# A change to a kernel

A Trainium2 kernel in raw Bass. Each change is traced through the code before it is run; then its result is given, and at the end why.

## The inputs

From the reference program:

~~~python
kernel_name = 'mk_gnn_ffn_d1_gnn_r8_9b7e7c'
~~~

The reference program's inputs, by name, type and shape:

~~~text
x: float32 [1250, 768]
src: int32 [21250]
dst: int32 [21250]
L0_gnn_W1: float32 [1024, 768]
L0_gnn_att_src1: float32 [8, 128]
L0_gnn_att_dst1: float32 [8, 128]
L0_gnn_b1: float32 [1024]
L0_gnn_W2: float32 [768, 1024]
L0_gnn_att_src2: float32 [1, 768]
L0_gnn_att_dst2: float32 [1, 768]
L0_gnn_b2: float32 [768]
L0_ffn_fc1_w: float32 [384, 768]
L0_ffn_fc1_b: float32 [384]
L0_ffn_fc2_w: float32 [768, 384]
L0_ffn_fc2_b: float32 [768]
L0_ffn_gate_pair: float32 [6, 2, 768]
L0_ffn_atom_in_w: float32 [5, 384, 768]
L0_ffn_atom_in_b: float32 [5, 384]
L0_ffn_atom_out_w: float32 [5, 768, 384]
L0_ffn_atom_out_b: float32 [5, 768]
L0_ffn_balance_bias: float32 [6, 2]
~~~

## The kernel

This version passes the check below. Parts that the changes do not touch are left out, as marked.

~~~python
from contextlib import ExitStack
import concourse.bass as bass
from concourse import mybir
F32 = mybir.dt.float32
F32R = mybir.dt.float32r
F16 = mybir.dt.float16
I32 = mybir.dt.int32
ACT = mybir.ActivationFunctionType
ALU = mybir.AluOpType
RMAX = bass.bass_isa.ReduceOp.max
N, D = 1250, 768
H, C = 8, 128
HC = H * C
FH = 384
NE = 21250
NP = 125
NT = N // NP
NG = NT // 2
GW = 2 * NP
CE = 125
NCH = NE // CE
NS = NCH // 2
SUB = 5
NW = NT * SUB
WD = N // NW
TRIP = 3
NTRIP = (NS + TRIP - 1) // TRIP
COLS = 2 * (NS + TRIP * NTRIP)
CLOSE = 16
KD, KC, KF = D // 128, HC // 128, FH // 128
HALF = D // 2
NCLS, NATOM = 6, 5
TOK = 32
QW = D // 4
UNIT0, PIECE = 256, 128
UNITS = [range(0, 8), range(8, NATOM * KF)]
SLOPE = 0.2
EPS = 1e-16
LN_EPS = 1e-5
NORM_EPS = 1e-12
FLOOR = -1e29
FIRST = 8 * NP
TBANK = [0, 1, 6, 7, 0]
TFREE = [0, -3, -2, -1, 1]
ATOM_SRC = [(0, 3), (0, 4), (1, 3), (1, 4), (2, 3), (2, 4)]
def ds(start, size):
    return bass.ds(start, size)
def alone(engine):
    engine.nop(nofuse=True)
def freed(engine, semaphore, value):
    if not (isinstance(value, int) and value <= 0):
        engine.wait_ge(semaphore, value)
def at(hh, k, lag):
    kk = k - lag
    return (kk // NG) % 2, kk % NG, 2 * NG * hh + kk, 2 * hh + kk // NG
def down_bank(i, j):
    return 2 if (i, j) == (NG - 1, 1) else 6
def gnn_ffn_kernel(nc, x, src_cols, dst_cols, dst_rows, W1, W1T, as1T, ad1T, b1c, W2, W2T, as2T, ad2T,
                   b2, fc1T, fc1b, fc2T, fc2b, gate_pair, atom_inT, atom_inb, atom_outT, atom_outb,
                   balance, out):
    h1_d = nc.dram_tensor("h1_scratch", (N, HC), F32).ap()
    row_d = nc.dram_tensor("src_logit_rows", (H, 2, N), F32).ap()
    lc_d = nc.dram_tensor("log_count_scratch", (N, N), F32).ap()
    ctx = ExitStack()
    with ctx:
        def sb(name, shape, dt=F32, where=ctx):
            return where.enter_context(nc.sbuf_tensor(name, shape, dt))
        def sem(name):
            return ctx.enter_context(nc.semaphore(name))
        ident = sb("ident", [128, 128])
# ... lines 71 to 73 left out
        attz = sb("attz", [C, H, 2 * H])
        watt1 = sb("watt1", [128, KD, 2 * H])
# ... lines 76 to 84 left out
        w1n_sb = sb("w1n_sb", [C, H, D], F32, w_ctx)
# ... lines 86 to 90 left out
        atom_w = [sb(f"atom_w{i}", [128, KD * FH], F32, w_ctx) for i in range(2)]
# ... lines 92 to 108 left out
        wrow1 = sb("wrow1", [2 * H, D], F32, early)
# ... lines 110 to 136 left out
        LC = sb("LC", [NP, NT, N])
        p1 = ExitStack()
# ... lines 139 to 147 left out
        var = [sb(f"var{p}", [NP, 1], F32, p1) for p in range(2)]
        rstd = [sb(f"rstd{p}", [NP, 1], F32, p1) for p in range(2)]
        nmr = [sb(f"nmr{p}", [NP, 1], F32, p1) for p in range(2)]
        pad1 = sb("pad1", [128, 150], F32, p1)
        xin = [sb(f"xin{p}", [NP, D], F32, p1) for p in range(2)]
        xn = [sb(f"xn{p}", [NP, D], F32, p1) for p in range(2)]
        w1_hi = sb("w1_hi", [128, KD, HC], F32R, p1)
        whole = ExitStack()
        w1_sb = sb("w1_sb", [128, KD, HC], F32, whole)
        whole.close()
        w1_lo = sb("w1_lo", [128, KD, HC], F32R, p1)
        xT_hi = [sb(f"xT_hi{p}", [128, KD, NP], F32R, p1) for p in range(2)]
        whole = ExitStack()
        xT = [sb(f"xT{p}", [128, KD, NP], F32, whole) for p in range(2)]
        whole.close()
        xT_lo = [sb(f"xT_lo{p}", [128, KD, NP], F32R, p1) for p in range(2)]
        h1st = [sb(f"h1st{p}", [NP, HC], F32, p1) for p in range(2)]
        rows1 = sb("rows1", [H, 2, N], F32, p1)
        tile_rows = [sb(f"tile_rows{p}", [2 * H, NP], F32, p1) for p in range(2)]
        p1.close()
        p3 = ExitStack()
        hT = sb("hT", [C, H, N], F32, p3)
        asb = [sb("asb0", [NP, 2, N], F32, p3), None]
        L = [sb(f"L{r}", [NP, N], F32, p3) for r in range(4)]
        asb[1] = sb("asb1", [NP, 2, N], F32, p3)
        nadh = [sb(f"nadh{q}", [NP, NT], F32, p3) for q in range(2)]
        mx = [sb(f"mx{q}", [NP, NT], F32, p3) for q in range(2)]
        nm = [sb(f"nm{q}", [NP, NT], F32, p3) for q in range(2)]
        den = [sb(f"den{q}", [NP, NT], F32, p3) for q in range(2)]
        dn = [sb(f"dn{q}", [NP, NT], F32, p3) for q in range(2)]
        rden = [sb(f"rden{q}", [NP, NT], F32, p3) for q in range(2)]
        h1s = [sb(f"h1s{q}", [NP, NT, C], F32, p3) for q in range(2)]
        PT = [sb(f"PT{s}", [NP, NT, GW], F32, p3) for s in range(2)]
        tmp = [sb(f"tmp{i}", [C, GW], F32, p3) for i in range(2)]
        rdb = [sb(f"rdb{i}", [C, GW], F32, p3) for i in range(2)]
        wrow2 = sb("wrow2", [2, HC], F32, p3)
        p3.close()
        p4 = ExitStack()
        x2f = [sb(f"x2f{j}", [NP, D], F32, p4) for j in range(2)]
        y5 = [sb(f"y5_{j}", [NP, D], F32, p4) for j in range(2)]
        ost = [sb(f"ost{j}", [NP, D], F32, p4) for j in range(2)]
        yT = sb("yT", [128, KD, 2, NP], F32, p4)
        gT = sb("gT", [128, KF, GW], F32, p4)
        atom_w.append(sb("atom_w2", [128, KD * FH], F32, p4))
        b2_sb = sb("b2_sb", [NP, D], F32, p4)
        pad4 = sb("pad4", [128, 90], F32, p4)
        w2_ctx = ExitStack()
        w2_hi = sb("w2_hi", [128, KC, D + 2], F32R, w2_ctx)
        w2_ctx.close()
# ... lines 197 to 211 left out
        as2c = [sb(f"as2c{p}", [NP, 1], F32, p4) for p in range(2)]
# ... lines 213 to 230 left out
        dots = sb("dots", [NCLS, 2], F32, p4)
        lg = [sb(f"lg{i}", [NCLS, 2], F32, p4) for i in range(4)]
        g1 = [sb(f"g1_{i}", [NCLS, 1], F32, p4) for i in range(6)]
        fc2b_sb = sb("fc2b_sb", [NP, D], F32, p4)
        bo = sb("bo", [NCLS, 2, D], F32, p4)
        p4.close()
        bank = [ctx.enter_context(nc.psum_tensor(f"bank{b}", [128, 512], F32)) for b in range(8)]
        consts_made = sem("consts_made")
        att1_in, att_in, w1n_in, w1_in, w2n_in, w2_in = (sem(n) for n in ("att1_in", "att_in", "w1n_in", "w1_in", "w2n_in", "w2_in"))
        ffn_in, bias_in, edges_in = sem("ffn_in"), sem("bias_in"), sem("edges_in")
        attz_set = sem("attz_set")
        wattp, watt_done = sem("wattp"), sem("watt_done")
        x_in = [sem(f"x_in{p}") for p in range(2)]
        stat_step, rstd_ready, xn_ready, xt_full, xT_ready = (
            sem(n) for n in ("stat_step", "rstd_ready", "xn_ready", "xt_full", "xT_ready"))
        logit_full, logit_rows, column_full, logit_done, h1_full, h1_out = (
            sem(n) for n in ("logit_full", "logit_rows", "column_full", "logit_done", "h1_full", "h1_out"))
        h1_stored = [sem(f"h1_stored{p}") for p in range(2)]
        rows_stored = sem("rows_stored")
# ... lines 250 to 254 left out
        cnt_full, ln_done, lc_done = (sem(n) for n in ("cnt_full", "ln_done", "lc_done"))
        lc_in = [sem(f"lc_in{t}") for t in range(NT)]
        lc_stored = [sem(f"lc_stored{p}") for p in range(2)]
        nmr_ready, asb_first, asb_last, table_in = sem("nmr_ready"), sem("asb_first"), sem("asb_last"), sem("table_in")
        head_in = [sem(f"head_in{q}") for q in range(2)]
        asb_in = [sem(f"asb_in{q}") for q in range(2)]
        nadh_done, stt_done, max_done, nm_ready = (sem(n) for n in ("nadh_done", "stt_done", "max_done", "nm_ready"))
        exp_done, tb_full, tb_evac, agg_done = (sem(n) for n in ("exp_done", "tb_full", "tb_evac", "agg_done"))
# ... lines 263 to 265 left out
        row_full, row_out = sem("row_full"), sem("row_out")
# ... lines 267 to 286 left out
        w1_hi_done, w1_lo_done, xT_lo_done = sem("w1_hi_done"), sem("w1_lo_done"), sem("xT_lo_done")
# ... lines 288 to 290 left out
        def _(sp):
            def load_x(t):
                sp.dma_start(xin[t % 2][:, :], x[t * NP:(t + 1) * NP, :]).then_inc(x_in[t % 2], 16)
            def load_next_x(t):
                sp.wait_ge(xn_ready, t - 1)
                load_x(t)
            def store_lc(t):
                sp.wait_ge(lc_done, t + 1)
                flat = lc_d.rearrange("n m -> (n m)")[t * NP * N:(t + 1) * NP * N]
                sp.dma_start(flat.rearrange("(w p r) -> p w r", w=SUB, p=NP),
                             LCw[t % 2][:, :].rearrange("p (w r) -> p w r", w=SUB)).then_inc(lc_stored[t % 2], 16)
            def load_lc(t):
                sp.wait_ge(lc_stored[t % 2], 16 * (t // 2 + 1))
                sp.dma_start(LC[:, t, :], lc_d[t * NP:(t + 1) * NP, :]).then_inc(lc_in[t], 16)
            def load_w2n(k):
                sp.dma_start(w2n_sb[:, k, :], W2[k * 128:(k + 1) * 128, :]).then_inc(w2n_in, 16)
# ... lines 307 to 316 left out
            sp.dma_start(b1_sb[:, :], b1c).then_inc(bias_in, 16)
            sp.dma_start(fc1b_sb[:, :], fc1b).then_inc(bias_in, 16)
            load_next_x(3)
            sp.wait_ge(wattp, 1)
            load_next_x(4)
            store_lc(0)
            for i in range(1, 8):
                store_lc(i)
                load_lc(i - 1)
                if i + 4 < NT:
                    load_next_x(i + 4)
                if i <= KD:
                    load_w2n(i - 1)
            def load_features(q, h):
                sp.dma_start(h1s[q][:, :, :], h1_d[:, ds(h * C, C)].rearrange("(s p) c -> p s c", p=NP)
                             ).then_inc(head_in[q], 16)
            def load_logits(q, h):
                row = row_d[ds(h, 1), :, :].rearrange("a b n -> a (b n)")
                sp.dma_start(asb[q][:, :, :].rearrange("p b n -> p (b n)"), row.to_broadcast([NP, 2 * N])
                             ).then_inc(asb_in[q], 16)
            store_lc(8)
            load_lc(7)
            sp.wait_ge(rows_stored, 16)
            sp.wait_ge(xt_full, NT)
            sp.dma_start(asb[0][:, :, 0:FIRST], row_d[0:1, :, 0:FIRST].to_broadcast([NP, 2, FIRST])
                         ).then_inc(asb_first, 16)
            store_lc(9)
            load_lc(8)
            for p in range(2):
                sp.wait_ge(h1_stored[p], 16 * NG)
            load_features(0, 0)
            load_lc(9)
            sp.wait_ge(rows_stored, 32)
            load_logits(1, 1)
            load_features(1, 1)
            with sp.Fori(0, H // 2 - 1) as hh:
                for q in range(2):
# ... lines 354 to 419 left out
        def _(pool):
# ... lines 421 to 454 left out
            pool.wait_ge(logit_rows, NT)
            pool.wait_ge(rows_stored, 16)
            pool.dma_start(row_d[:, :, FIRST:N], rows1[:, :, FIRST:N]).then_inc(rows_stored, 16)
            pool.wait_ge(rows_stored, 32)
            pool.wait_ge(xt_full, NT)
            pool.dma_start(asb[0][:, :, FIRST:N], row_d[0:1, :, FIRST:N].to_broadcast([NP, 2, N - FIRST])
                           ).then_inc(asb_last, 16)
            def load_x5(i, j):
                t = 2 * i + j
                pool.dma_start(x5[j][:, :], x[t * NP:(t + 1) * NP, :]).then_inc(x5_in[j], 16)
# ... lines 465 to 489 left out
        @block.scalar
        def _(act):
            act.wait_ge(edges_in, 48)
            act.dma_start(w1n_sb[:, :, :], W1.rearrange("(h c) d -> c h d", c=C)).then_inc(w1n_in, 16)
            act.dma_start(w1_sb[:, :, :], W1T.rearrange("(k p) n -> p k n", p=128)).then_inc(w1_in, 16)
            def normalise(t):
                p = t % 2
                act.wait_ge(nmr_ready, t + 1)
                freed(act, xt_full, t - 1)
                act.activation(xn[p][:, :], xin[p][:, :], ACT.Identity, bias=nmr[p][:, 0:1],
                               scale=rstd[p][:, 0:1]).then_inc(xn_ready, 1)
            def rows_turned(t):
                p = t % 2
                act.wait_ge(xt_full, t + 1)
                freed(act, h1_full, t - 1)
                act.copy(xT[p][:, 0:4, :], bank[3][:, 0:4 * NP].rearrange("p (k n) -> p k n", k=4))
                act.copy(xT[p][:, 4:6, :], bank[4][:, 0:2 * NP].rearrange("p (k n) -> p k n", k=2))
                act.copy(xT_hi[p][:, 0:4, :], bank[3][:, 0:4 * NP].rearrange("p (k n) -> p k n", k=4))
                act.copy(xT_hi[p][:, 4:6, :], bank[4][:, 0:2 * NP].rearrange("p (k n) -> p k n", k=2)
                         ).then_inc(xT_ready, 1)
            def log_counts(t):
                act.wait_ge(cnt_full, t + 1)
                freed(act, lc_stored[t % 2], 16 * (t // 2))
                for b in range(3):
                    c0, c1 = b * 2 * GW, min((b + 1) * 2 * GW, SUB * GW)
                    last = act.activation(LCw[t % 2][:, c0:c1], bank[b][0:NP, 0:c1 - c0], ACT.Ln,
                                          bias=tiny[:, 0:1], scale=2.0)
                last.then_inc(ln_done, 1)
            def features_out(t):
                act.wait_ge(h1_full, t + 1)
                freed(act, h1_stored[t % 2], 16 * (t // 2))
                for half in range(2):
                    c = act.copy(h1st[t % 2][:, half * 512:(half + 1) * 512], bank[6 + half][0:NP, :])
                c.then_inc(h1_out, 1)
            def store_h1(t):
                act.wait_ge(h1_out, t + 1)
                act.dma_start(h1_d[t * NP:(t + 1) * NP, :], h1st[t % 2][:, :]).then_inc(h1_stored[t % 2], 16)
            act.wait_ge(consts_made, 4)
            act.activation(nmr[0][:, :], tiny[:, :], ACT.Ln, bias=tiny[:, 0:1], scale=2.0).then_inc(table_in, 1)
            normalise(0)
            rows_turned(0)
            normalise(1)
            rows_turned(1)
            log_counts(0)
            act.wait_ge(w1_in, 16)
            for k in range(KD):
                act.copy(w1_hi[:, k, :], w1_sb[:, k, :]).then_inc(w1_hi_done, 1)
            normalise(2)
            log_counts(1)
            for i in range(1, NT):
                features_out(i - 1)
                if i + 1 < NT:
                    log_counts(i + 1)
                store_h1(i - 1)
# ... lines 544 to 585 left out
            def relu(hh, k, first=False, last=False):
# ... lines 587 to 589 left out
                q, g, n, h = at(hh, k, lag)
                if first and k == lag:
                    act.wait_ge(bias_in, 16 * 2)
                    for p in range(2):
                        act.wait_ge(lc_stored[p], 16 * NG)
                act.wait_ge(mul_done, n + 1)
                act.activation(hT[:, ds(h, 1), g * GW:(g + 1) * GW].rearrange("c h n -> c (h n)"),
                               tmp[(k - lag) % 2][:, :], ACT.Relu, bias=b1_sb[:, ds(h, 1)], scale=1.0
                               ).then_inc(relu_done, 1)
            def step(hh, k, **at_end):
                evac(hh, k, **at_end)
                rdb_copy(hh, k, **at_end)
                if not (at_end.get("first") and k == 0):
                    exp(hh, k, **at_end)
                relu(hh, k, **at_end)
# ... lines 605 to 624 left out
            def tile_of_hT(p, i):
                freed(act, h2_full, 2 * i + (p - 1))
                act.copy(h1Tt_hi[p][:, :, :], hT[:, :, ds((2 * i + p) * NP, NP)]).then_inc(tile_ready, 1)
            def h2_out(p, i):
                act.wait_ge(h2_full, 2 * i + (p + 1))
                act.copy(h2[:, ds(2 * i + p, 1), 0:HALF].rearrange("p t n -> p (t n)"),
                         bank[2 * p][0:NP, 0:HALF]).then_inc(h2a_done, 1)
# ... lines 632 to 700 left out
        def _(pe):
            def spans_turned():
                pe.wait_ge(consts_made, 2)
                pe.wait_ge(span_step, 5)
                pe.transpose(bank[7][0:2 * NW, 0:NS], vv[:, :], ident[0:NS, 0:NS]).then_inc(span_turned, 1)
                pe.wait_ge(span_step, 6)
                pe.transpose(bank[7][0:1, 128:128 + 2 * NW], vm[:, :], ident[0:2 * NW, 0:2 * NW]
                             ).then_inc(span_turned, 1)
            def count_edges(t):
                trips = pe.value_load(plan[0:1, NT + t:NT + t + 1], min_val=1, max_val=32 * NT * NTRIP + 31)
                count = (trips & 31).with_bounds(min_val=1, max_val=NTRIP)
                before = (trips >> 5).with_bounds(min_val=0, max_val=NT * NTRIP)
                freed(pe, ln_done, t)
                if t == NT - 1:
                    pe.wait_ge(ln_done, NT - 1)
                for b, width in enumerate((2 * GW, 2 * GW, GW)):
                    pe.matmul(bank[b][0:NP, 0:width], zeros16[:, 0:NP],
                              iota2[:, :, :].rearrange("p r j -> p (r j)")[:, 0:width],
                              start=True, stop=False, skip_group_check=True)
                with pe.Fori(0, count) as c:
                    for w in range(SUB):
                        pe.wait_ge(hot_ready[w], before + c + 1)
                        for q in range(TRIP):
                            for j in range(2):
                                mm = pe.matmul(bank[w // 2][0:NP, (w % 2) * GW:(w % 2 + 1) * GW], hotk[w][:, q, :, j],
                                               hotr[w][:, q, :, j], start=False, stop=False, skip_group_check=True)
                        mm.then_inc(hot_used[w], 1)
                for b in range(3):
                    mm = pe.matmul(bank[b][0:NP, 0:CLOSE], zeros16[:, 0:NP],
                                   iota2[:, :, :].rearrange("p r j -> p (r j)")[:, 0:CLOSE],
                                   start=False, stop=True, skip_group_check=True)
                mm.then_inc(cnt_full, 1)
            def turn(t):
                pe.wait_ge(xn_ready, t + 1)
                freed(pe, xT_ready, t)
                for k in range(KD):
                    b, c = (3, k) if k < 4 else (4, k - 4)
                    mm = pe.transpose(bank[b][:, c * NP:(c + 1) * NP], xn[t % 2][:, k * 128:(k + 1) * 128],
                                      ident[0:NP, 0:NP])
                mm.then_inc(xt_full, 1)
            def logit_products(t):
                pe.wait_ge(xT_ready, t + 1)
                freed(pe, logit_done, t)
                for k in range(KD):
                    mm = pe.matmul(bank[5][0:2 * H, 0:NP], watt1[:, k, :], xT[t % 2][:, k, :],
                                   start=(k == 0), stop=(k == KD - 1))
                mm.then_inc(logit_full, 1)
            def logit_columns(t):
                pe.wait_ge(logit_rows, t + 1)
                alone(pe)
                pe.transpose(bank[5][0:NP, 128:128 + 2 * H], tile_rows[t % 2][:, :], ident[0:2 * H, 0:2 * H]
                             ).then_inc(column_full, 1)
            def products(t):
                freed(pe, h1_out, t)
                for part, (rows, weights) in enumerate(((xT_hi, w1_hi), (xT_hi, w1_lo), (xT_lo, w1_hi))):
                    if part == 2:
                        pe.wait_ge(xT_lo_done, t + 1)
                    for half in range(2):
                        for k in range(KD):
                            if t == 0 and half == 0 and part < 2:
                                pe.wait_ge((w1_hi_done, w1_lo_done)[part], k + 1)
                            mm = pe.matmul(bank[6 + half][0:NP, :], rows[t % 2][:, k, :],
                                           weights[:, k, half * 512:(half + 1) * 512],
                                           start=(part == 0 and k == 0), stop=(part == 2 and k == KD - 1))
                    if part == 1:
                        logit_columns(t)
                mm.then_inc(h1_full, 1)
            spans_turned()
            turn(0)
            pe.wait_ge(consts_made, 14)
            pe.wait_ge(plan_ready, 1)
            count_edges(0)
            turn(1)
            pe.wait_ge(w1n_in, 16)
            pe.wait_ge(attz_set, 3)
            for h in range(H):
                for c in range(4):
                    mm = pe.matmul(bank[6][32 * c:32 * c + 2 * H, 0:QW], attz[:, h, :], w1n_sb[:, h, c * QW:(c + 1) * QW],
                                   start=(h == 0), stop=(h == H - 1))
            mm.then_inc(wattp, 1)
            count_edges(1)
            pe.wait_ge(watt_done, 1)
            for k in range(KD):
                mm = pe.transpose(bank[5][:, 2 * H * k:2 * H * (k + 1)], wrow1[:, k * 128:(k + 1) * 128],
                                  ident[0:2 * H, 0:2 * H])
            mm.then_inc(wattp, 1)
            pe.wait_ge(watt_done, 2)
            for i in range(NT):
                logit_products(i)
                if 1 <= i < NT - 1:
                    turn(i + 1)
                products(i)
                if i + 2 < NT:
# ... lines 794 to 802 left out
            def turn_bank(hh, k, b, first=False, last=False):
                lag = 1
                if (first and k < lag) or (last and k - lag >= 2 * NG):
                    return
                q, g, n, h = at(hh, k, lag)
                if b == 0:
                    pe.wait_ge(exp_done, n + 1)
                if not (first and k == lag and b < 4):
                    pe.wait_ge(tb_evac, NG * n + TFREE[b])
                for s in range(2):
                    for j in range(2):
                        mm = pe.transpose(bank[TBANK[b]][0:NP, (2 * s + j) * NP:(2 * s + j + 1) * NP],
                                          L[(2 * (k - lag) + j) % 4][:, (2 * b + s) * NP:(2 * b + s + 1) * NP],
                                          ident[0:NP, 0:NP])
                mm.then_inc(tb_full, 1)
            def aggregate(hh, k, b, first=False, last=False):
                lag = 2
                if (first and k < lag) or (last and k - lag >= 2 * NG):
                    return
                q, g, n, h = at(hh, k, lag)
                if b == 0:
                    pe.wait_ge(tb_evac, NG * n + NG)
                    if g == 0:
                        pe.wait_ge(head_in[q], 16 * (hh + 1))
                    if not (first and k - lag < 2):
                        pe.wait_ge(mul_done, n + -1)
                for s in range(2 * b, 2 * b + 2):
                    mm = pe.matmul(bank[2 + (k - lag) % 2][:, 0:GW], h1s[q][:, s, :], PT[(k - lag) % 2][:, s, :],
                                   start=(s == 0), stop=(s == NT - 1))
                if b == 4:
                    mm.then_inc(agg_done, 1)
            def spread(hh, k, first=False, last=False):
# ... lines 835 to 840 left out
                    pe.wait_ge(rdb_ready, n + -1)
                for j in range(2):
                    t = 2 * g + j
                    mm = pe.matmul(bank[4 + (k - lag) % 2][:, j * NP:(j + 1) * NP],
                                   rden[q][:, t:t + 1].to_broadcast([NP, C]), ident[0:NP, 0:NP],
                                   start=True, stop=True)
                mm.then_inc(rdb_full, 1)
            def step(hh, k, **at_end):
                for b in range(4):
                    turn_bank(hh, k, b, **at_end)
                spread(hh, k, **at_end)
                aggregate(hh, k, 0, **at_end)
                turn_bank(hh, k, 4, **at_end)
                for b in range(1, 5):
                    aggregate(hh, k, b, **at_end)
            pe.wait_ge(h1_out, NT)
            pe.wait_ge(ln_done, NT)
            for k in range(2 * NG):
                if k == 2:
# ... lines 860 to 875 left out
            def second_features(p, i):
                pe.wait_ge(tile_ready, 2 * i + (p + 1))
                freed(pe, h2a_done, 2 * i + (p - 1))
                freed(pe, h2b_done, 2 * i + (p - 1))
                for part, (rows, weights, split) in enumerate(((h1Tt_hi, w2_hi, w2_hi_done), (h1Tt_hi, w2_lo, w2_lo_done),
                                                               (h1Tt_lo, w2_hi, None))):
                    if part == 2:
                        pe.wait_ge(tile_lo_done, 2 * i + (p + 1))
                    for k in range(KC):
                        if part < 2 and p == 0 and isinstance(i, int) and i == 0:
                            pe.wait_ge(split, k + 1)
                        for b, (c0, w) in enumerate(((0, HALF), (HALF, HALF + 2))):
                            mm = pe.matmul(bank[2 * p + b][0:NP, 0:w], rows[p][:, k, :], weights[:, k, c0:c0 + w],
                                           start=(part == 0 and k == 0), stop=(part == 2 and k == KC - 1))
                mm.then_inc(h2_full, 1)
            def spread_logits(p, i):
                pe.wait_ge(h2b_done, 2 * i + (p + 1))
                freed(pe, row_out, 2 * i + (p - 1))
                pe.matmul(bank[4 + p][0:NP, 0:NP], as2c[p][:, 0:1].to_broadcast([NP, NP]), ident[0:NP, 0:NP],
                          start=True, stop=True).then_inc(row_full, 1)
            second_features(0, 0)
            second_features(1, 0)
            spread_logits(0, 0)
# ... lines 899 to 1040 left out
        def _(dve):
            def statistics(t):
                p = t % 2
                dve.wait_ge(x_in[p], 16 * (t // 2 + 1))
                for b in range(2):
                    s = dve.bn_stats(stats[p][:, b, :], xin[p][:, b * HALF:(b + 1) * HALF])
                s.then_inc(stat_step, 1)
                dve.wait_ge(stat_step, 3 * t + 1)
                freed(dve, nmr_ready, t - 1)
                alone(dve)
                dve.bn_aggr(mv[p][:, :], stats[p][:, :, :]).then_inc(stat_step, 1)
                dve.wait_ge(stat_step, 3 * t + 2)
                dve.tensor_scalar(var[p][:, :], mv[p][:, 1:2], LN_EPS, None, ALU.add).then_inc(stat_step, 1)
# ... lines 1054 to 1092 left out
            def then(ins):
                planned[0] += 1
                ins.then_inc(plan_step, 1)
                dve.wait_ge(plan_step, planned[0])
# ... lines 1097 to 1116 left out
            dve.tensor_copy(plan[:, :], packed[:, :]).then_inc(plan_ready, 1)
            def local_rows(t):
                dve.tensor_scalar(g16[t % 2][:, :], gcol[:, :], -float(t * SUB * NP), None, ALU.add).then_inc(g16_set, 1)
            def one_hots(t):
                starts = dve.value_load(plan[0:1, t:t + 1], min_val=0, max_val=(NS << 15) - 1)
                trips = dve.value_load(plan[0:1, NT + t:NT + t + 1], min_val=1, max_val=32 * NT * NTRIP + 31)
                start = (starts >> 15).with_bounds(min_val=0, max_val=NS - 1)
                count = (trips & 31).with_bounds(min_val=1, max_val=NTRIP)
                before = (trips >> 5).with_bounds(min_val=0, max_val=NT * NTRIP)
                dve.wait_ge(g16_set, t + 1)
                with dve.Fori(0, count) as c:
                    for w in range(SUB):
                        away = ((starts >> (3 * w)) & 7).with_bounds(min_val=0, max_val=7)
                        pair = (start + away + TRIP * c).with_bounds(min_val=0, max_val=COLS // 2 - TRIP)
                        dve.wait_ge(hot_used[w], before + c + 1)
                        dve.tensor_tensor(hotr[w][:, :, :, :],
                                          iota2[:, 0:GW, :].unsqueeze(1).to_broadcast([CE, TRIP, GW, 2]),
                                          r16[:, ds(2 * pair, 2 * TRIP)].rearrange("p (q j) -> p q j", j=2)
                                          .unsqueeze(2).to_broadcast([CE, TRIP, GW, 2]), ALU.is_equal)
                        dve.tensor_tensor(hotk[w][:, :, :, :],
                                          iota2[:, w * NP:(w + 1) * NP, :].unsqueeze(1).to_broadcast([CE, TRIP, NP, 2]),
                                          g16[t % 2][:, ds(2 * pair, 2 * TRIP)].rearrange("p (q j) -> p q j", j=2)
                                          .unsqueeze(2).to_broadcast([CE, TRIP, NP, 2]), ALU.is_equal
                                          ).then_inc(hot_ready[w], 1)
                if t + 1 < NT:
                    local_rows(t + 1)
            def mend(t):
                dve.wait_ge(ln_done, t + 1)
                v = LCw[t % 2][:, :]
                dve.scalar_tensor_tensor(v, v, 1e30, v, ALU.mult, ALU.min).then_inc(lc_done, 1)
            def logits_out(t):
                p = t % 2
                dve.wait_ge(logit_full, t + 1)
                freed(dve, column_full, t - 1)
                dve.tensor_copy(tile_rows[p][:, :], bank[5][0:2 * H, 0:NP])
                dve.tensor_copy(rows1[:, 0, t * NP:(t + 1) * NP], bank[5][0:H, 0:NP])
                dve.tensor_scalar(rows1[:, 1, t * NP:(t + 1) * NP], bank[5][0:H, 0:NP], SLOPE, None, ALU.mult
                                  ).then_inc(logit_rows, 1)
                dve.tensor_tensor(xT_lo[p][:, :, :], xT[p][:, :, :], xT_hi[p][:, :, :].bitcast(F32), ALU.subtract
                                  ).then_inc(xT_lo_done, 1)
            def logit_columns_out(t):
                dve.wait_ge(column_full, t + 1)
                dve.tensor_scalar(nad1[:, :, t], bank[5][0:NP, 128 + H:128 + 2 * H], SLOPE - 1.0, None, ALU.mult
                                  ).then_inc(logit_done, 1)
            def wrow2_out():
                dve.wait_ge(wattp, 3)
                for p in range(2):
                    dve.wait_ge(h1_stored[p], 16 * NG)
                dve.wait_ge(rows_stored, 32)
                for c in range(4):
                    r = dve.tensor_copy(wrow2[:, c * 256:(c + 1) * 256], bank[4][32 * c:32 * c + 2, 0:256])
                r.then_inc(watt_done, 1)
            def watt2_out():
                dve.wait_ge(wattp, 4)
# ... lines 1171 to 1182 left out
            local_rows(0)
            dve.wait_ge(plan_ready, 1)
            dve.wait_ge(consts_made, 14)
            one_hots(0)
            statistics(2)
            one_hots(1)
            for k in range(KD):
                dve.wait_ge(w1_hi_done, k + 1)
                dve.tensor_tensor(w1_lo[:, k, :], w1_sb[:, k, :], w1_hi[:, k, :].bitcast(F32), ALU.subtract
                                  ).then_inc(w1_lo_done, 1)
                if k == 1:
                    dve.wait_ge(wattp, 1)
                    for c in range(4):
                        r = dve.tensor_copy(wrow1[:, c * QW:(c + 1) * QW], bank[6][32 * c:32 * c + 2 * H, 0:QW])
                    r.then_inc(watt_done, 1)
                if k == 4:
                    dve.wait_ge(wattp, 2)
                    dve.tensor_copy(watt1[:, :, :], bank[5][:, 0:2 * H * KD].rearrange("p (k c) -> p k c", k=KD)
                                    ).then_inc(watt_done, 1)
            mend(0)
            for i in range(NT):
                logits_out(i)
                if i + 3 < NT:
                    statistics(i + 3)
                if i + 2 < NT:
                    one_hots(i + 2)
                logit_columns_out(i)
                if i + 1 < NT:
                    mend(i + 1)
            dve.wait_ge(logit_done, NT)
            dve.wait_ge(h1_full, NT)
            def logits(hh, k, first=False, last=False):
                if last:
                    return
# ... lines 1217 to 1226 left out
                for j in range(2):
                    r, t = (2 * k + j) % 4, 2 * g + j
                    if not (first and k < 2):
                        dve.wait_ge(tb_full, NG * n + -NG)
                    dve.scalar_tensor_tensor(L[r][:, :], asb[q][:, 1, :], nadh[q][:, t:t + 1], asb[q][:, 0, :],
                                             ALU.add, ALU.max).then_inc(stt_done, 1)
                for j in range(2):
                    r, t = (2 * k + j) % 4, 2 * g + j
# ... lines 1235 to 1265 left out
            def step(hh, k, **at_end):
                logits(hh, k, **at_end)
                reciprocals(hh, k, **at_end)
                multiply(hh, k, **at_end)
# ... lines 1270 to 1303 left out
            def tile_row(p, i):
                row_of(bank[4 + p], 2 * i + p, (2 * i + p) * NP, NP)
# ... lines 1306 to 1469 left out
def kernel(**inputs):
# ... lines 1471 to 1503 left out
    for name, value in fed.items():
        value = np.ascontiguousarray(value)
        arrays[f"in_{name}"] = value
        args.append(nc.dram_tensor(f"in_{name}", value.shape, mybir.dt.from_np(value.dtype), kind="ExternalInput").ap())
    out = nc.dram_tensor("out_0", (N, D), F32, kind="ExternalOutput").ap()
# ... lines 1509 to 1512 left out
~~~

## The check

Each version is built for the chip and then run in the instruction-level simulator with its race detector on. The run must end, and the outputs must be finite and agree with the reference within bounds. A version can fail by a data race, a semaphore race, a deadlock, NaN or inf, wrong values, a read of memory that it has not written, or a refusal by the build. The simulator fills memory that was never written with NaN and refuses most reads of bytes that still belong to an earlier tile.

## Change 1, to the kernel above

~~~diff
--- before.py
+++ after.py
@@ -148,7 +148,6 @@
         var = [sb(f"var{p}", [NP, 1], F32, p1) for p in range(2)]
         rstd = [sb(f"rstd{p}", [NP, 1], F32, p1) for p in range(2)]
         nmr = [sb(f"nmr{p}", [NP, 1], F32, p1) for p in range(2)]
-        pad1 = sb("pad1", [128, 150], F32, p1)
         xin = [sb(f"xin{p}", [NP, D], F32, p1) for p in range(2)]
         xn = [sb(f"xn{p}", [NP, D], F32, p1) for p in range(2)]
         w1_hi = sb("w1_hi", [128, KD, HC], F32R, p1)
@@ -161,36 +160,29 @@
         xT = [sb(f"xT{p}", [128, KD, NP], F32, whole) for p in range(2)]
         whole.close()
         xT_lo = [sb(f"xT_lo{p}", [128, KD, NP], F32R, p1) for p in range(2)]
+        xT_lo_first = sb("xT_lo_first", [128, KD, NP], F32R, p1)
         h1st = [sb(f"h1st{p}", [NP, HC], F32, p1) for p in range(2)]
         rows1 = sb("rows1", [H, 2, N], F32, p1)
         tile_rows = [sb(f"tile_rows{p}", [2 * H, NP], F32, p1) for p in range(2)]
         p1.close()
         p3 = ExitStack()
-        hT = sb("hT", [C, H, N], F32, p3)
         asb = [sb("asb0", [NP, 2, N], F32, p3), None]
         L = [sb(f"L{r}", [NP, N], F32, p3) for r in range(4)]
         asb[1] = sb("asb1", [NP, 2, N], F32, p3)
+        h1s = [sb(f"h1s{q}", [NP, NT, C], F32, p3) for q in range(2)]
         nadh = [sb(f"nadh{q}", [NP, NT], F32, p3) for q in range(2)]
         mx = [sb(f"mx{q}", [NP, NT], F32, p3) for q in range(2)]
         nm = [sb(f"nm{q}", [NP, NT], F32, p3) for q in range(2)]
         den = [sb(f"den{q}", [NP, NT], F32, p3) for q in range(2)]
         dn = [sb(f"dn{q}", [NP, NT], F32, p3) for q in range(2)]
         rden = [sb(f"rden{q}", [NP, NT], F32, p3) for q in range(2)]
-        h1s = [sb(f"h1s{q}", [NP, NT, C], F32, p3) for q in range(2)]
-        PT = [sb(f"PT{s}", [NP, NT, GW], F32, p3) for s in range(2)]
         tmp = [sb(f"tmp{i}", [C, GW], F32, p3) for i in range(2)]
         rdb = [sb(f"rdb{i}", [C, GW], F32, p3) for i in range(2)]
         wrow2 = sb("wrow2", [2, HC], F32, p3)
+        PT = [sb(f"PT{s}", [NP, NT, GW], F32, p3) for s in range(2)]
+        hT = sb("hT", [C, H, N], F32, p3)
         p3.close()
         p4 = ExitStack()
-        x2f = [sb(f"x2f{j}", [NP, D], F32, p4) for j in range(2)]
-        y5 = [sb(f"y5_{j}", [NP, D], F32, p4) for j in range(2)]
-        ost = [sb(f"ost{j}", [NP, D], F32, p4) for j in range(2)]
-        yT = sb("yT", [128, KD, 2, NP], F32, p4)
-        gT = sb("gT", [128, KF, GW], F32, p4)
-        atom_w.append(sb("atom_w2", [128, KD * FH], F32, p4))
-        b2_sb = sb("b2_sb", [NP, D], F32, p4)
-        pad4 = sb("pad4", [128, 90], F32, p4)
         w2_ctx = ExitStack()
         w2_hi = sb("w2_hi", [128, KC, D + 2], F32R, w2_ctx)
         w2_ctx.close()
@@ -231,12 +223,21 @@
         dots = sb("dots", [NCLS, 2], F32, p4)
         lg = [sb(f"lg{i}", [NCLS, 2], F32, p4) for i in range(4)]
         g1 = [sb(f"g1_{i}", [NCLS, 1], F32, p4) for i in range(6)]
+        pad4 = sb("pad4", [128, 104], F32, p4)
+        x2f = [sb(f"x2f{j}", [NP, D], F32, p4) for j in range(2)]
+        y5 = [sb(f"y5_{j}", [NP, D], F32, p4) for j in range(2)]
+        ost = [sb(f"ost{j}", [NP, D], F32, p4) for j in range(2)]
+        yT = sb("yT", [128, KD, 2, NP], F32, p4)
+        gT = sb("gT", [128, KF, GW], F32, p4)
+        atom_w.append(sb("atom_w2", [128, KD * FH], F32, p4))
+        b2_sb = sb("b2_sb", [NP, D], F32, p4)
         fc2b_sb = sb("fc2b_sb", [NP, D], F32, p4)
         bo = sb("bo", [NCLS, 2, D], F32, p4)
         p4.close()
         bank = [ctx.enter_context(nc.psum_tensor(f"bank{b}", [128, 512], F32)) for b in range(8)]
         consts_made = sem("consts_made")
-        att1_in, att_in, w1n_in, w1_in, w2n_in, w2_in = (sem(n) for n in ("att1_in", "att_in", "w1n_in", "w1_in", "w2n_in", "w2_in"))
+        att1_in, att_in, w1n_in, w2n_in, w2_in = (sem(n) for n in ("att1_in", "att_in", "w1n_in", "w2n_in", "w2_in"))
+        w1_in = [sem(f"w1_in{i}") for i in range(2)]
         ffn_in, bias_in, edges_in = sem("ffn_in"), sem("bias_in"), sem("edges_in")
         attz_set = sem("attz_set")
         wattp, watt_done = sem("wattp"), sem("watt_done")
@@ -256,6 +257,7 @@
         lc_in = [sem(f"lc_in{t}") for t in range(NT)]
         lc_stored = [sem(f"lc_stored{p}") for p in range(2)]
         nmr_ready, asb_first, asb_last, table_in = sem("nmr_ready"), sem("asb_first"), sem("asb_last"), sem("table_in")
+        head_first = sem("head_first")
         head_in = [sem(f"head_in{q}") for q in range(2)]
         asb_in = [sem(f"asb_in{q}") for q in range(2)]
         nadh_done, stt_done, max_done, nm_ready = (sem(n) for n in ("nadh_done", "stt_done", "max_done", "nm_ready"))
@@ -317,14 +319,12 @@
             sp.dma_start(b1_sb[:, :], b1c).then_inc(bias_in, 16)
             sp.dma_start(fc1b_sb[:, :], fc1b).then_inc(bias_in, 16)
             load_next_x(3)
-            sp.wait_ge(wattp, 1)
-            load_next_x(4)
             store_lc(0)
             for i in range(1, 8):
                 store_lc(i)
                 load_lc(i - 1)
-                if i + 4 < NT:
-                    load_next_x(i + 4)
+                if i == 1:
+                    sp.wait_ge(wattp, 1)
                 if i <= KD:
                     load_w2n(i - 1)
             def load_features(q, h):
@@ -334,19 +334,26 @@
                 row = row_d[ds(h, 1), :, :].rearrange("a b n -> a (b n)")
                 sp.dma_start(asb[q][:, :, :].rearrange("p b n -> p (b n)"), row.to_broadcast([NP, 2 * N])
                              ).then_inc(asb_in[q], 16)
+            sp.wait_ge(rows_stored, 16)
+            sp.wait_ge(cnt_full, NT)
+            sp.dma_start(asb[0][:, :, 0:FIRST], row_d[0:1, :, 0:FIRST].to_broadcast([NP, 2, FIRST])
+                         ).then_inc(asb_first, 16)
             store_lc(8)
             load_lc(7)
-            sp.wait_ge(rows_stored, 16)
-            sp.wait_ge(xt_full, NT)
-            sp.dma_start(asb[0][:, :, 0:FIRST], row_d[0:1, :, 0:FIRST].to_broadcast([NP, 2, FIRST])
-                         ).then_inc(asb_first, 16)
+            for p in range(2):
+                sp.wait_ge(h1_stored[p], 16 * (NG - 1))
+            sp.wait_ge(xn_ready, NT)
+            sp.dma_start(h1s[0][:, 0:8, :], h1_d[0:FIRST, 0:C].rearrange("(s p) c -> p s c", p=NP)
+                         ).then_inc(head_first, 16)
             store_lc(9)
             load_lc(8)
             for p in range(2):
                 sp.wait_ge(h1_stored[p], 16 * NG)
-            load_features(0, 0)
+            sp.dma_start(h1s[0][:, 8:NT, :], h1_d[FIRST:N, 0:C].rearrange("(s p) c -> p s c", p=NP)
+                         ).then_inc(head_in[0], 16)
             load_lc(9)
             sp.wait_ge(rows_stored, 32)
+            sp.wait_ge(xt_full, NT)
             load_logits(1, 1)
             load_features(1, 1)
             with sp.Fori(0, H // 2 - 1) as hh:
@@ -456,7 +463,7 @@
             pool.wait_ge(rows_stored, 16)
             pool.dma_start(row_d[:, :, FIRST:N], rows1[:, :, FIRST:N]).then_inc(rows_stored, 16)
             pool.wait_ge(rows_stored, 32)
-            pool.wait_ge(xt_full, NT)
+            pool.wait_ge(cnt_full, NT)
             pool.dma_start(asb[0][:, :, FIRST:N], row_d[0:1, :, FIRST:N].to_broadcast([NP, 2, N - FIRST])
                            ).then_inc(asb_last, 16)
             def load_x5(i, j):
@@ -490,8 +497,10 @@
         @block.scalar
         def _(act):
             act.wait_ge(edges_in, 48)
+            for k in range(0, KD, 3):
+                act.dma_start(w1_sb[:, k:k + 3, :], W1T.rearrange("(k p) n -> p k n", p=128)[:, k:k + 3, :]
+                              ).then_inc(w1_in[k // 3], 16)
             act.dma_start(w1n_sb[:, :, :], W1.rearrange("(h c) d -> c h d", c=C)).then_inc(w1n_in, 16)
-            act.dma_start(w1_sb[:, :, :], W1T.rearrange("(k p) n -> p k n", p=128)).then_inc(w1_in, 16)
             def normalise(t):
                 p = t % 2
                 act.wait_ge(nmr_ready, t + 1)
@@ -526,18 +535,27 @@
                 act.dma_start(h1_d[t * NP:(t + 1) * NP, :], h1st[t % 2][:, :]).then_inc(h1_stored[t % 2], 16)
             act.wait_ge(consts_made, 4)
             act.activation(nmr[0][:, :], tiny[:, :], ACT.Ln, bias=tiny[:, 0:1], scale=2.0).then_inc(table_in, 1)
+            def load_x(t):
+                act.wait_ge(xn_ready, t - 1)
+                act.dma_start(xin[t % 2][:, :], x[t * NP:(t + 1) * NP, :]).then_inc(x_in[t % 2], 16)
             normalise(0)
             rows_turned(0)
             normalise(1)
+            for k in range(KD):
+                if k % 3 == 0:
+                    act.wait_ge(w1_in[k // 3], 16)
+                act.copy(w1_hi[:, k, :], w1_sb[:, k, :]).then_inc(w1_hi_done, 1)
             rows_turned(1)
             log_counts(0)
-            act.wait_ge(w1_in, 16)
-            for k in range(KD):
-                act.copy(w1_hi[:, k, :], w1_sb[:, k, :]).then_inc(w1_hi_done, 1)
             normalise(2)
+            features_out(0)
+            load_x(4)
             log_counts(1)
             for i in range(1, NT):
-                features_out(i - 1)
+                if i > 1:
+                    features_out(i - 1)
+                    if i + 3 < NT:
+                        load_x(i + 3)
                 if i + 1 < NT:
                     log_counts(i + 1)
                 store_h1(i - 1)
@@ -590,8 +608,6 @@
                 q, g, n, h = at(hh, k, lag)
                 if first and k == lag:
                     act.wait_ge(bias_in, 16 * 2)
-                    for p in range(2):
-                        act.wait_ge(lc_stored[p], 16 * NG)
                 act.wait_ge(mul_done, n + 1)
                 act.activation(hT[:, ds(h, 1), g * GW:(g + 1) * GW].rearrange("c h n -> c (h n)"),
                                tmp[(k - lag) % 2][:, :], ACT.Relu, bias=b1_sb[:, ds(h, 1)], scale=1.0
@@ -752,7 +768,8 @@
                              ).then_inc(column_full, 1)
             def products(t):
                 freed(pe, h1_out, t)
-                for part, (rows, weights) in enumerate(((xT_hi, w1_hi), (xT_hi, w1_lo), (xT_lo, w1_hi))):
+                low = xT_lo if t else [xT_lo_first]
+                for part, (rows, weights) in enumerate(((xT_hi, w1_hi), (xT_hi, w1_lo), (low, w1_hi))):
                     if part == 2:
                         pe.wait_ge(xT_lo_done, t + 1)
                     for half in range(2):
@@ -762,7 +779,7 @@
                             mm = pe.matmul(bank[6 + half][0:NP, :], rows[t % 2][:, k, :],
                                            weights[:, k, half * 512:(half + 1) * 512],
                                            start=(part == 0 and k == 0), stop=(part == 2 and k == KD - 1))
-                    if part == 1:
+                    if t > 0 and part == (0 if t == NT - 1 else 1):
                         logit_columns(t)
                 mm.then_inc(h1_full, 1)
             spans_turned()
@@ -771,23 +788,28 @@
             pe.wait_ge(plan_ready, 1)
             count_edges(0)
             turn(1)
+            pe.wait_ge(xT_ready, 1)
+            products(0)
             pe.wait_ge(w1n_in, 16)
             pe.wait_ge(attz_set, 3)
             for h in range(H):
                 for c in range(4):
-                    mm = pe.matmul(bank[6][32 * c:32 * c + 2 * H, 0:QW], attz[:, h, :], w1n_sb[:, h, c * QW:(c + 1) * QW],
+                    mm = pe.matmul(bank[5][32 * c:32 * c + 2 * H, 0:QW], attz[:, h, :], w1n_sb[:, h, c * QW:(c + 1) * QW],
                                    start=(h == 0), stop=(h == H - 1))
             mm.then_inc(wattp, 1)
             count_edges(1)
             pe.wait_ge(watt_done, 1)
             for k in range(KD):
-                mm = pe.transpose(bank[5][:, 2 * H * k:2 * H * (k + 1)], wrow1[:, k * 128:(k + 1) * 128],
+                mm = pe.transpose(bank[5][:, 256 + 2 * H * k:256 + 2 * H * (k + 1)], wrow1[:, k * 128:(k + 1) * 128],
                                   ident[0:2 * H, 0:2 * H])
             mm.then_inc(wattp, 1)
             pe.wait_ge(watt_done, 2)
-            for i in range(NT):
+            logit_products(0)
+            count_edges(2)
+            logit_columns(0)
+            for i in range(1, NT):
                 logit_products(i)
-                if 1 <= i < NT - 1:
+                if i < NT - 1:
                     turn(i + 1)
                 products(i)
                 if i + 2 < NT:
@@ -807,6 +829,8 @@
                 q, g, n, h = at(hh, k, lag)
                 if b == 0:
                     pe.wait_ge(exp_done, n + 1)
+                if first and k == lag and b == 2:
+                    pe.wait_ge(h1_out, NT)
                 if not (first and k == lag and b < 4):
                     pe.wait_ge(tb_evac, NG * n + TFREE[b])
                 for s in range(2):
@@ -823,6 +847,8 @@
                 if b == 0:
                     pe.wait_ge(tb_evac, NG * n + NG)
                     if g == 0:
+                        if first and k == lag:
+                            pe.wait_ge(head_first, 16)
                         pe.wait_ge(head_in[q], 16 * (hh + 1))
                     if not (first and k - lag < 2):
                         pe.wait_ge(mul_done, n + -1)
@@ -841,9 +867,8 @@
                     pe.wait_ge(rdb_ready, n + -1)
                 for j in range(2):
                     t = 2 * g + j
-                    mm = pe.matmul(bank[4 + (k - lag) % 2][:, j * NP:(j + 1) * NP],
-                                   rden[q][:, t:t + 1].to_broadcast([NP, C]), ident[0:NP, 0:NP],
-                                   start=True, stop=True)
+                    mm = pe.transpose(bank[4 + (k - lag) % 2][:, j * NP:(j + 1) * NP],
+                                      rden[q][:, t:t + 1].to_broadcast([NP, C]), ident[0:NP, 0:NP])
                 mm.then_inc(rdb_full, 1)
             def step(hh, k, **at_end):
                 for b in range(4):
@@ -853,7 +878,6 @@
                 turn_bank(hh, k, 4, **at_end)
                 for b in range(1, 5):
                     aggregate(hh, k, b, **at_end)
-            pe.wait_ge(h1_out, NT)
             pe.wait_ge(ln_done, NT)
             for k in range(2 * NG):
                 if k == 2:
@@ -891,8 +915,8 @@
             def spread_logits(p, i):
                 pe.wait_ge(h2b_done, 2 * i + (p + 1))
                 freed(pe, row_out, 2 * i + (p - 1))
-                pe.matmul(bank[4 + p][0:NP, 0:NP], as2c[p][:, 0:1].to_broadcast([NP, NP]), ident[0:NP, 0:NP],
-                          start=True, stop=True).then_inc(row_full, 1)
+                pe.transpose(bank[4 + p][0:NP, 0:NP], as2c[p][:, 0:1].to_broadcast([NP, NP]), ident[0:NP, 0:NP]
+                             ).then_inc(row_full, 1)
             second_features(0, 0)
             second_features(1, 0)
             spread_logits(0, 0)
@@ -1117,9 +1141,11 @@
             dve.tensor_copy(plan[:, :], packed[:, :]).then_inc(plan_ready, 1)
             def local_rows(t):
                 dve.tensor_scalar(g16[t % 2][:, :], gcol[:, :], -float(t * SUB * NP), None, ALU.add).then_inc(g16_set, 1)
-            def one_hots(t):
+            def plan_of(t):
                 starts = dve.value_load(plan[0:1, t:t + 1], min_val=0, max_val=(NS << 15) - 1)
                 trips = dve.value_load(plan[0:1, NT + t:NT + t + 1], min_val=1, max_val=32 * NT * NTRIP + 31)
+                return starts, trips
+            def one_hots(t, starts, trips):
                 start = (starts >> 15).with_bounds(min_val=0, max_val=NS - 1)
                 count = (trips & 31).with_bounds(min_val=1, max_val=NTRIP)
                 before = (trips >> 5).with_bounds(min_val=0, max_val=NT * NTRIP)
@@ -1140,6 +1166,7 @@
                                           ).then_inc(hot_ready[w], 1)
                 if t + 1 < NT:
                     local_rows(t + 1)
+                    return plan_of(t + 1)
             def mend(t):
                 dve.wait_ge(ln_done, t + 1)
                 v = LCw[t % 2][:, :]
@@ -1152,7 +1179,11 @@
                 dve.tensor_copy(rows1[:, 0, t * NP:(t + 1) * NP], bank[5][0:H, 0:NP])
                 dve.tensor_scalar(rows1[:, 1, t * NP:(t + 1) * NP], bank[5][0:H, 0:NP], SLOPE, None, ALU.mult
                                   ).then_inc(logit_rows, 1)
-                dve.tensor_tensor(xT_lo[p][:, :, :], xT[p][:, :, :], xT_hi[p][:, :, :].bitcast(F32), ALU.subtract
+            def rows_lower(t):
+                p = t % 2
+                dve.wait_ge(xT_ready, t + 1)
+                low = xT_lo[p] if t else xT_lo_first
+                dve.tensor_tensor(low[:, :, :], xT[p][:, :, :], xT_hi[p][:, :, :].bitcast(F32), ALU.subtract
                                   ).then_inc(xT_lo_done, 1)
             def logit_columns_out(t):
                 dve.wait_ge(column_full, t + 1)
@@ -1160,9 +1191,6 @@
                                   ).then_inc(logit_done, 1)
             def wrow2_out():
                 dve.wait_ge(wattp, 3)
-                for p in range(2):
-                    dve.wait_ge(h1_stored[p], 16 * NG)
-                dve.wait_ge(rows_stored, 32)
                 for c in range(4):
                     r = dve.tensor_copy(wrow2[:, c * 256:(c + 1) * 256], bank[4][32 * c:32 * c + 2, 0:256])
                 r.then_inc(watt_done, 1)
@@ -1183,34 +1211,36 @@
             local_rows(0)
             dve.wait_ge(plan_ready, 1)
             dve.wait_ge(consts_made, 14)
-            one_hots(0)
-            statistics(2)
-            one_hots(1)
+            ahead = one_hots(0, *plan_of(0))
             for k in range(KD):
                 dve.wait_ge(w1_hi_done, k + 1)
                 dve.tensor_tensor(w1_lo[:, k, :], w1_sb[:, k, :], w1_hi[:, k, :].bitcast(F32), ALU.subtract
                                   ).then_inc(w1_lo_done, 1)
-                if k == 1:
-                    dve.wait_ge(wattp, 1)
-                    for c in range(4):
-                        r = dve.tensor_copy(wrow1[:, c * QW:(c + 1) * QW], bank[6][32 * c:32 * c + 2 * H, 0:QW])
-                    r.then_inc(watt_done, 1)
-                if k == 4:
-                    dve.wait_ge(wattp, 2)
-                    dve.tensor_copy(watt1[:, :, :], bank[5][:, 0:2 * H * KD].rearrange("p (k c) -> p k c", k=KD)
-                                    ).then_inc(watt_done, 1)
+            rows_lower(0)
+            ahead = one_hots(1, *ahead)
+            statistics(2)
+            dve.wait_ge(wattp, 1)
+            for c in range(4):
+                r = dve.tensor_copy(wrow1[:, c * QW:(c + 1) * QW], bank[5][32 * c:32 * c + 2 * H, 0:QW])
+            r.then_inc(watt_done, 1)
             mend(0)
+            dve.wait_ge(wattp, 2)
+            dve.tensor_copy(watt1[:, :, :], bank[5][:, 256:256 + 2 * H * KD].rearrange("p (k c) -> p k c", k=KD)
+                            ).then_inc(watt_done, 1)
             for i in range(NT):
                 logits_out(i)
+                if i > 0:
+                    rows_lower(i)
+                if i + 2 < NT:
+                    ahead = one_hots(i + 2, *ahead)
+                logit_columns_out(i)
                 if i + 3 < NT:
                     statistics(i + 3)
-                if i + 2 < NT:
-                    one_hots(i + 2)
-                logit_columns_out(i)
                 if i + 1 < NT:
                     mend(i + 1)
             dve.wait_ge(logit_done, NT)
-            dve.wait_ge(h1_full, NT)
+            dve.wait_ge(cnt_full, NT)
+            dve.wait_ge(xt_full, NT)
             def logits(hh, k, first=False, last=False):
                 if last:
                     return
@@ -1228,6 +1258,8 @@
                     r, t = (2 * k + j) % 4, 2 * g + j
                     if not (first and k < 2):
                         dve.wait_ge(tb_full, NG * n + -NG)
+                    elif k == 1:
+                        dve.wait_ge(lc_stored[0], 16 * NG)
                     dve.scalar_tensor_tensor(L[r][:, :], asb[q][:, 1, :], nadh[q][:, t:t + 1], asb[q][:, 0, :],
                                              ALU.add, ALU.max).then_inc(stt_done, 1)
                 for j in range(2):
~~~

### Trace

1. Hunks in order.
- p1: `pad1` (600 B) goes.
- `xT_lo_first` (3000 B) is added. p3 becomes asb0, L, asb1, h1s, small columns, tmp, rdb, wrow2, PT, hT. In p4 the group x2f to b2_sb moves behind `g1`, with `pad4` 104 wide.
- Semaphores: `w1_in` becomes two; `head_first` is new.
- SP: x loads from tile 4 move to ACT; asb0's first part waits `cnt_full`; h1s[0] is loaded in two parts. Pool waits `cnt_full`.
- ACT: W1T in two DMAs; w1_hi copies earlier; `features_out(0)` earlier; `load_x`. `relu` loses two waits.
- PE: `products(0)` runs before the W·a products, which go to bank 5; `logit_products(0)`, `count_edges(2)` and `logit_columns(0)` leave the loop; the `h1_out` wait moves; two broadcast matmuls become transposes.
- DVE: `plan_of`, `rows_lower`, reordering, waits changed.

2. Does `rows_lower(0)` destroy a live tile? `xT` is allocated in `whole`, closed, and `xT_lo` takes the same bytes. `logit_products(0)` now reads `xT[0]` after `products(0)`, so an in-place low part would be wrong. `low = xT_lo[p] if t else xT_lo_first` avoids it, and PE uses `[xT_lo_first]` at t=0, index 0. For t=1 and t=9 `rows_lower(t)` follows `logits_out(t)`, which waited `logit_full` t+1, so xT was already read.

3. Can `rows_turned(2)` overwrite `xT[0]` before `logit_products(0)` reads it? `h1_full` 1 no longer implies that read. The wait `xt_full` 3 does: turn(2) stands in the loop at i=1, behind `logit_products(0)`, and the Trainium skill's TensorE page says matmuls complete in program order. Closed by `act.wait_ge(xt_full, t + 1)`.

4. Bank 5 start-up. The W·a products write rows 32c to 32c+15, columns 0:192; DVE copies them and raises `watt_done` 1. PE waits that, then transposes to columns 256:352. DVE copies to watt1 and raises `watt_done` 2, which PE awaits before `logit_products(0)`. The four c groups lie in separate quadrants, so their interleaved starts do not clear one another, by the PSUM page. `products(0)` uses banks 6 and 7; bank 7's span data were read before `plan_ready`, awaited earlier by PE.

5. Start-up deadlock? PE: turn(0), counts(0), turn(1), products(0). ACT: normalise(1), six w1_hi copies gated by `w1_in[0]` and `w1_in[1]`, rows_turned(1), log_counts(0). DVE: one_hots(0), w1_lo, rows_lower(0), one_hots(1), statistics(2). products(0) needs w1_hi, w1_lo and `xT_lo_done` 1, all ahead of one_hots(1). PE then reaches counts(1), needing `ln_done` 1 from log_counts(0). normalise(2) follows statistics(2). No cycle.

6. Loop trips. i=0 on DVE: logits_out(0), one_hots(2), columns_out(0), statistics(3), mend(1). PE: logit_products(0), counts(2), logit_columns(0). Matched. PE i=1 needs `logit_done` 1, `xn_ready` 3 and `h1_out` 1, all available. At t=9 `logit_columns` follows part 0 and waits `logit_rows` 10, raised before rows_lower. The last read of bank 5 carries that increment, so no bank conflict. `ahead` is None only after one_hots(9).

7. x loads. `load_x(4)` waits `xn_ready` 3, raised by normalise(2) just before on ACT. At i=2, `load_x(5)` waits 4, so normalise(3) must sit in the hidden tail of i=1; those lines are left out. The last is t=9 at i=6. Each buffer's increments come in turn, one load in flight per `x_in[p]`, so counts 32, 48, 64, 80 are unambiguous.

8. p3 places, summing the sizes alone: asb0 0–10000, L 10000–30000, asb1 30000–40000, h1s 40000–50240, small columns 50240–50720, tmp and rdb to 54720, wrow2 to 58816, PT to 78816, hT to 118816. Does nadh hit w1_hi while `products(9)` runs, `h1_full` having gone from DVE? w1_hi's offset depends on left-out p1 lines. The new `dve.wait_ge(xt_full, NT)` fits nadh lying in xn[1], with w1_hi beyond the small columns. The printed lines do not prove it.

9. h1s[0], first 8 tiles, 40000–44096 on those sums. It needs `h1_stored` 64 per parity, rows 0–999, equal to FIRST. `xn_ready` 10 frees xin. If it reaches xn[0], turn(8) precedes counts(9) on PE, and SP already waited `cnt_full` 10. The rest waits 80. PE waits `head_first` and `head_in[0]` 16; together they cover both parts.

10. L over LCw. At k=1 DVE waits `lc_stored[0]` 80 only, so LCw[1] must lie at about 30000 or beyond; the declaring lines are left out. asb1's load follows load_lc(9), which waits `lc_stored[1]` 80. Does DVE's wait hang? SP issues store_lc(8) after `cnt_full` 10, which needs `ln_done` 9, hence store_lc(6), already made. It does not hang.

11. wrow2, PT and tmp overlie w1_hi and w1_lo. Their writers follow `wattp` 3, `tb_full`, `rdb_full` or `agg_done`, all raised by PE behind products(9). For wrow2 that place is left out. hT over h1st starts at h=7, after `head_in[0]`, hence after `h1_stored` 80.

12. Of the attention's banks, 0–2 are free by `ln_done` NT and bank 3 by `xT_ready` 10, awaited in logit_products(9). Banks 6 and 7 first serve b=2 and b=3, behind `pe.wait_ge(h1_out, NT)`. Bank 0 or 1 earlier needs nothing from h1.

13. Transposes: in [125,128], identity [125,125], out [128,125], fp32 both sides. This computes the same `in.T @ identity`, with no accumulation, and the same form as `turn`.

14. LC and w2n. load_lc(0) follows store_lc(1), which needs mend(1), after watt1's copy, so wrow1 is dead. load_w2n follows `wattp` 1. The p4 move puts w2_hi over asb0 and L, as before relative to them (old start 40080 against asb0 at 40000), x2f over PT, and y5 to b2_sb over hT.

15. Space: p1 grows 2400 B and p4 by 56 B; the total cannot be formed.

16. Weighing. Every printed order closes. The riskiest access is the nadh write with `h1_full` gone, which the `xt_full` wait seems to cover; LCw[1] against L[3] and the p4 overlay are next. The forecast is a pass, with a data race as the main alternative.

Verdict before the run: it passes the check (chance of passing: 77 in 100).

### Result

The version passed the check.

## Why change 1 passed

A near version failed with a semaphore race:

~~~text
SemaphoreRace: Activation (I-452) waits for semaphore $104 w1_in >= 16, which can be met by Activation (I-437) (incremented it to 16) and also by Activation (I-438) (incremented it to 32): on hardware the wait may pass after either.
~~~

From that version to this one:

~~~diff
--- before.py
+++ after.py
@@ -161,4 +161,5 @@
         whole.close()
         xT_lo = [sb(f"xT_lo{p}", [128, KD, NP], F32R, p1) for p in range(2)]
+        xT_lo_first = sb("xT_lo_first", [128, KD, NP], F32R, p1)
         h1st = [sb(f"h1st{p}", [NP, HC], F32, p1) for p in range(2)]
         rows1 = sb("rows1", [H, 2, N], F32, p1)
@@ -236,5 +237,6 @@
         bank = [ctx.enter_context(nc.psum_tensor(f"bank{b}", [128, 512], F32)) for b in range(8)]
         consts_made = sem("consts_made")
-        att1_in, att_in, w1n_in, w1_in, w2n_in, w2_in = (sem(n) for n in ("att1_in", "att_in", "w1n_in", "w1_in", "w2n_in", "w2_in"))
+        att1_in, att_in, w1n_in, w2n_in, w2_in = (sem(n) for n in ("att1_in", "att_in", "w1n_in", "w2n_in", "w2_in"))
+        w1_in = [sem(f"w1_in{i}") for i in range(2)]
         ffn_in, bias_in, edges_in = sem("ffn_in"), sem("bias_in"), sem("edges_in")
         attz_set = sem("attz_set")
@@ -497,5 +499,6 @@
             act.wait_ge(edges_in, 48)
             for k in range(0, KD, 3):
-                act.dma_start(w1_sb[:, k:k + 3, :], W1T.rearrange("(k p) n -> p k n", p=128)[:, k:k + 3, :]).then_inc(w1_in, 16)
+                act.dma_start(w1_sb[:, k:k + 3, :], W1T.rearrange("(k p) n -> p k n", p=128)[:, k:k + 3, :]
+                              ).then_inc(w1_in[k // 3], 16)
             act.dma_start(w1n_sb[:, :, :], W1.rearrange("(h c) d -> c h d", c=C)).then_inc(w1n_in, 16)
             def normalise(t):
@@ -541,5 +544,5 @@
             for k in range(KD):
                 if k % 3 == 0:
-                    act.wait_ge(w1_in, 16 * (k // 3 + 1))
+                    act.wait_ge(w1_in[k // 3], 16)
                 act.copy(w1_hi[:, k, :], w1_sb[:, k, :]).then_inc(w1_hi_done, 1)
             rows_turned(1)
@@ -766,5 +769,6 @@
             def products(t):
                 freed(pe, h1_out, t)
-                for part, (rows, weights) in enumerate(((xT_hi, w1_hi), (xT_hi, w1_lo), (xT_lo, w1_hi))):
+                low = xT_lo if t else [xT_lo_first]
+                for part, (rows, weights) in enumerate(((xT_hi, w1_hi), (xT_hi, w1_lo), (low, w1_hi))):
                     if part == 2:
                         pe.wait_ge(xT_lo_done, t + 1)
@@ -1179,5 +1183,6 @@
                 p = t % 2
                 dve.wait_ge(xT_ready, t + 1)
-                dve.tensor_tensor(xT_lo[p][:, :, :], xT[p][:, :, :], xT_hi[p][:, :, :].bitcast(F32), ALU.subtract
+                low = xT_lo[p] if t else xT_lo_first
+                dve.tensor_tensor(low[:, :, :], xT[p][:, :, :], xT_hi[p][:, :, :].bitcast(F32), ALU.subtract
                                   ).then_inc(xT_lo_done, 1)
             def logit_columns_out(t):
~~~

The change splits the W1T load into two DMAs that are in flight together, and the copies into `w1_hi` begin on the first half. That is where it could most easily have broken. What keeps it right is one semaphore per half: `.then_inc(w1_in[k // 3], 16)` on the load and `act.wait_ge(w1_in[k // 3], 16)` before copies 0 and 3, so each count of 16 has one source.

The near version put both loads on one `w1_in` and waited `16 * (k // 3 + 1)`. Its message says the wait for 16 (I-452) can be met by I-437 or by I-438. The DMA page of the Trainium skill gives the same rule: two DMAs in flight must not share a semaphore on which a wait counts only the first, since engines of the later one can fill the earlier one's count. The message and that page decide this.

The second difference is `xT_lo_first`. `xT_lo` takes the bytes of the closed `xT`, and `logit_products(0)` now reads `xT[0]` after `products(0)`. The near version's in-place `rows_lower(0)` would likely have spoiled `watt1`'s logits for tile 0; its run stopped at the semaphore, so that effect is not run.

On a chip. No chip run of this version is shown, and a pass in the simulator leaves that open.

The trace in hindsight. Step 2 closed the overwritten `xT[0]`. The semaphore that the near version shows was not examined: step 1 lists "`w1_in` becomes two" and step 5 only uses it for progress, so half of the real risk went unclosed.

Step 14's "(old start 40080 against asb0 at 40000)" is a sum of sizes: before the change `hT` stood first in p3, 8 × 1250 × 4 = 40000 bytes, while the old p4 group up to `pad4` comes to 18432 + 6000 + 3000 + 9216 + 3072 + 360 = 40080. Those sums are right for the old layout. Step 13 gives the shapes of `spread` as if for both transposes; `spread_logits` turns [125,125] into [125,125], which leaves its conclusion standing.

Steps 7, 8, 10, 11 and 14 rested partly on left-out lines. The pass settles the doubts over `nadh`, `LCw[1]` and the p4 overlay for the simulator alone.

To carry over. When one load is split into several DMAs in flight together, check that each partial wait has its own semaphore; when a reader moves later, check whether an in-place overlay now destroys its operand first.
